# A change to a kernel

A Trainium2 kernel in raw Bass. Each change is traced through the code before it is run; then its result is given, and at the end why.

## The inputs

From the reference program:

~~~python
kernel_name = 'mk_gnn_resnorm_d4_gnn_r8_66adf8'
~~~

The reference program's inputs, by name, type and shape:

~~~text
x: float32 [6250, 64]
src: int32 [206250]
dst: int32 [206250]
edge_attr_16: float32 [206250, 16]
edge_attr_64: float32 [206250, 64]
edge_weight: float32 [206250]
L0_gnn_emb_ea: float32 [16, 64]
L0_gnn_Wl0: float32 [64, 64]
L0_gnn_bl0: float32 [64]
L0_gnn_Wr0: float32 [64, 64]
L0_gnn_Wl1: float32 [64, 64]
L0_gnn_bl1: float32 [64]
L0_gnn_Wr1: float32 [64, 64]
L0_gnn_Wl2: float32 [64, 64]
L0_gnn_bl2: float32 [64]
L0_gnn_Wr2: float32 [64, 64]
L1_gnn_W1_0: float32 [64, 64]
L1_gnn_W2_0: float32 [64, 64]
L1_gnn_W1_1: float32 [64, 64]
L1_gnn_W2_1: float32 [64, 64]
L3_gnn_W1: float32 [64, 64]
L3_gnn_as1: float32 [8, 8]
L3_gnn_ad1: float32 [8, 8]
L3_gnn_b1: float32 [64]
L3_gnn_W2: float32 [64, 64]
L3_gnn_as2: float32 [8, 8]
L3_gnn_ad2: float32 [8, 8]
L3_gnn_b2: float32 [64]
L3_gnn_W3: float32 [64, 64]
L3_gnn_as3: float32 [8, 8]
L3_gnn_ad3: float32 [8, 8]
L3_gnn_b3: float32 [64]
~~~

## The kernel

This version passes the check below. Parts that the changes do not touch are left out, as marked.

~~~python
import itertools
import numpy as np
import concourse.bass as bass
from concourse import mybir
from concourse.alu_op_type import AluOpType as ALU
from contextlib import ExitStack
F32 = mybir.dt.float32
B16 = mybir.dt.bfloat16
I32 = mybir.dt.int32
ACT = mybir.ActivationFunctionType
AX = mybir.AxisListType.X
N, E, D, EA, H, C = 6250, 206250, 64, 16, 8, 8
P = 128
# ... lines 14 to 21 left out
WIN = 32
SUB = P // H
NSUB = WIN // SUB
R = 3
# ... lines 26 to 32 left out
TS = NP // P
GB = 4
SL = 112
MW = 120
NBK = 46
PC = 4
NPC = TS // PC
# ... lines 40 to 50 left out
NGC = TS // GC
assert TS == PC * NPC and TS == GC * NGC and NG == PARTS * PART and 2 * NG <= 512
# ... lines 53 to 62 left out
        self.handle, self.base = handle, 0
# ... lines 64 to 67 left out
def due(count):
    return not isinstance(count, int) or count > 0
class Chain:
    def __init__(self, engine, sem):
        self.engine, self.sem, self.n, self.offset, self.per = engine, sem, 0, 0, 0
# ... lines 73 to 84 left out
def build(nc, A, out):
    ctx = ExitStack()
    with ctx:
# ... lines 88 to 95 left out
        bins = dram("bins", ((NBK * SL + GB * GE) * TS, PW))
        adj = dram("adj", (NBK, P, TS * MW))
# ... lines 98 to 180 left out
        far_hot, cells, pays = lay(xT[:], [(RR, PC * MW), (RR, PC * PW), (RR, PC * PW)])
        near, turned, adj_out, attr64, attr_first, attr_bin = lay(work[:], [
            (R, PC * SLW // 2), (R, PC * P), (R, PC * MW), (R, G * D), (R, P), (GB, P)])
        near_later, attr_later, parts_later = lay(work[:], [(RR, PC * SLW // 2), (RR, P), (3, TS * D // 2)])
# ... lines 185 to 198 left out
        blocks = lay(work[:], [(NGC, GC * MW)])[0] + lay(xT[:], [(NGC, GC * MW)])[0]
        NBL = len(blocks)
# ... lines 201 to 211 left out
        both = spare_y[:, 0:GT * (TS + GT)].rearrange("p (j n) -> p j n", n=TS + GT)
# ... lines 213 to 230 left out
        scores = ctx.enter_context(nc.psum_tensor("scores", [P, 1024], F32))
        scores2 = ctx.enter_context(nc.psum_tensor("scores2", [P, 1024], F32))
        bank = {i: ctx.enter_context(nc.psum_tensor(f"bank{i}", [P, 512], F32)) for i in [4, 5, 6, 7]}
        bank[0], bank[1], bank[2], bank[3] = scores2[:, 0:512], scores2[:, 512:1024], scores[:, 0:512], scores[:, 512:1024]
# ... lines 235 to 251 left out
        s_attr64 = [sem(f"wide_attributes_loaded{i}") for i in range(R)]
# ... lines 253 to 259 left out
        names = ["bad_counted", "bad_summed", "ids_split", "bins_hot", "bins_counted", "meta_ready", "ranked", "slot_ready", "bin_ea_ready", "pay_ready",
                 "spread", "near_ready", "fetched", "joined", "cells_ready", "far_hot_ready", "weighed", "turned_ready", "adj_ready",
                 "adj_out_ready", "cells_summed", "accumulated", "auxsel_ready",
                 "rows_free", "ea_ready", "sum_ready", "aux_ready", "sel_ready", "pre_ready", "msg_ready", "acc_done",
                 "auxacc_done", "rep_ready", "scores_ready", "cols_ready", "far_ready", "max_done",
# ... lines 265 to 270 left out
        earlier = work[:, R * GE:R * GE + P]
# ... lines 272 to 281 left out
        with nc.Block() as block:
# ... lines 283 to 300 left out
            def _(ve):
# ... lines 302 to 322 left out
                link.mark(nc.vector.tensor_scalar(blockbase[:], counts[:, 0:NBK], float(SL * TS), None, ALU.mult))
# ... lines 324 to 347 left out
                link(nc.vector.tensor_scalar(clamped, placed, 1.0, float(MW), ALU.max, ALU.min))
# ... lines 349 to 406 left out
        def further(engine, group, window=None, closing=None, whole=0, opening=None):
# ... lines 408 to 439 left out
        def sum_further(name, table, attr, aux):
            n_load = 1 + attr + aux
            width = D + 1 if aux else D
            with nc.Block() as block:
# ... lines 444 to 467 left out
                def _(pe):
# ... lines 469 to 473 left out
                    def window(g, k, start):
# ... lines 475 to 480 left out
                        for j in range(G):
                            last = nc.tensor.matmul(bank[3][0:width, 0:WIN], msg[0][:, j, 0:width], sel[0][:, j, :],
# ... lines 483 to 486 left out
                def _(ve):
                    nc.vector.memset(shift[:], 0.0).then_inc(f_done.handle, 1)
                    def cleared():
                        settle(ve, nc.vector.memset(accT[0:width, :], 0.0))
# ... lines 491 to 505 left out
                    def window(g, k, start):
# ... lines 507 to 510 left out
                        w = accT[0:width, ds(start, WIN)]
                        settle(ve, nc.vector.tensor_tensor(w, w, bank[3][0:width, 0:WIN], ALU.add))
# ... lines 513 to 518 left out
        def gat_further(name):
            with nc.Block() as block:
# ... lines 521 to 571 left out
                def _(ac):
                    def group(g):
                        ac.wait_ge(f_rows.handle, (g + 1) * 16 * G)
                        ac.sem_inc(s_passed.handle, 1)
                        nc.scalar.activation(rep[:].rearrange("p j (a h) -> p j a h", h=H),
                                             bc(rows[0][:, :, D:ROW], [P, G, SUB, H], 2), ACT.Copy
                                             ).then_inc(f_rep.handle, 1)
                    def window(g, k, start):
# ... lines 580 to 588 left out
                        nc.scalar.activation(avm[:], bank[6][0:WIN, 64:64 + 2 * H], ACT.Copy).then_inc(token_scalar_tensor.handle, 1)
# ... lines 590 to 624 left out
                        a = auxT[0:H, ds(start, WIN)]
                        nc.vector.tensor_copy(adw[:], a)
                        settle(ve, nc.vector.tensor_tensor(U[:, 0, :], m, a, ALU.add))
                        settle(ve, nc.vector.tensor_tensor(m, m, bank[6][0:H, 0:WIN], ALU.max))
                        settle(ve, nc.vector.tensor_tensor(U[:, 1, :], m, a, ALU.add))
                        settle(ve, nc.vector.scalar_tensor_tensor(V[:], U[:], SLOPE, U[:], ALU.mult, ALU.max))
                        nc.vector.tensor_tensor(dif[:], V[:, 0, :], V[:, 1, :], ALU.subtract).then_inc(token_vector_tensor.handle, 1)
                        ve.wait_ge(token_tensor_vector.handle, 1)
                        ve.sem_clear(token_tensor_vector.handle)
                        ed = bank[4][:, 0:G * 2 * H].rearrange("p (j v) -> p j v", v=2 * H)
                        settle(ve, nc.vector.tensor_tensor(z[:], rows[0][:, :, D:ROW], ed[:, :, 0:H], ALU.add))
                        settle(ve, nc.vector.scalar_tensor_tensor(z[:], z[:], SLOPE, z[:], ALU.mult, ALU.max))
                        settle(ve, nc.vector.tensor_tensor(z[:], z[:], ed[:, :, H:2 * H], ALU.subtract))
                        nc.vector.tensor_scalar(z[:], z[:], 0.0, None, ALU.min).then_inc(token_vector_scalar.handle, 1)
                        ve.wait_ge(token_scalar_vector.handle, 1)
                        ve.sem_clear(token_scalar_vector.handle)
                        nc.vector.tensor_tensor(msg[0][:, :, 0:D].rearrange("p j (h c) -> p j h c", c=C),
                                                     rows[0][:, :, 0:D].rearrange("p j (h c) -> p j h c", c=C),
                                                     bc(msg[0][:, :, D:ROW], [P, G, H, C], 3), ALU.mult).then_inc(token_vector_tensor.handle, 1)
                        ve.wait_ge(token_tensor_vector.handle, 1)
                        ve.sem_clear(token_tensor_vector.handle)
                        w = accT[0:ROW, ds(start, WIN)]
                        settle(ve, nc.vector.tensor_tensor(w, w, bank[5][0:ROW, 64:64 + WIN], ALU.mult))
                        settle(ve, nc.vector.tensor_tensor(w, w, bank[5][0:ROW, 0:WIN], ALU.add))
                    def closing(g):
                        nc.vector.memset(base_col[:], 0.0).then_inc(f_done.handle, 1)
                    further(ve, group, window, closing)
        def over_blocks(body, B):
            for b in range(UB):
                body(b, b, 0)
            def rest(fori):
                for b in range(UB, B):
                    body(b, b % UB, b // UB)
            return rest
        def after(b, u, it, n):
            return b + n, (u + n) % UB, it + (u + n) // UB
        def laps(per, u, it, j, ring):
            k = per * u + j
            return k % ring, it * (per * UB // ring) + k // ring
        def wait(engine, *pairs):
            some = [(s, c) for s, c in pairs if due(c)]
            for s, c in some:
                engine.wait_ge(s.handle, s.at(c))
            if any(not isinstance(c, int) for s, c in some):
                engine.sem_inc(s_passed.handle, 1)
        def sage_pass(name, table, nodes, B, per, first_pass=False):
            g0, n1 = GB * B, NG - GB * B
            width = D + 1 if first_pass else D
            attr_ring = attr_first if first_pass else attr_later
            AR = len(attr_ring)
            ea_banks = [bank[0]] if first_pass else [bank[0], bank[1]]
            at_plain = [5] if first_pass else [2, 8]
            at_sums = 8
            flush = [0, 3, 7, 12] if first_pass else [3, 7, 12]
            add_at = 2 if first_pass else 4
            plain_after = 0 if first_pass else 1
            at_bin = [1, 4, 7, 10]
            at_aux = [2, 4, 6, 9, 11]
            assert len(at_plain) == per and 0 < n1 - per * B and (per == 1 or not first_pass) and (n1 - per * B == 1 or not first_pass)
            spares = n1 - per * B
            pieces = NPC * B
            cellf = [c.rearrange("p (k w) -> p k w", w=PW) for c in cells]
# ... lines 687 to 698 stand in the diff
                return (per + 1) * b + j - (max(0, b - B) if isinstance(b, int) else 0)
            def spare_spot(k):
                return (*after(B - 1, (B - 1) % UB, (B - 1) // UB, 1 + k // per), k % per)
            def spot(b, u, it, i, n):
                return (*after(b, u, it, (i + n) // NPC), (i + n) % NPC)
            def binned_ahead(b):
                return first_pass and not (isinstance(b, int) and b + LEAD >= B)
            with nc.Block() as block:
                @block.sync
                def _(sp):
                    def plain_loads(b, u, it, j):
                        n = per * b + j
                        a, lap = laps(per, u, it, j, AR)
                        wait(sp, (q["ea_ready"], n - AR + 1))
                        sp.dma_start(attr_ring[a][0:G * EA, :], A["attr16"][ds(n + g0, 1), :, :].rearrange("o k e -> (o k) e")
                                     ).then_inc(s_attr[a].handle, 16)
                    def source_load(b, u):
                        wait(sp, (q["ids_split"], b - 1))
                        sp.dma_start(ids[u % 2][:], A["src_cols"][:, ds(GT * b, GT)]).then_inc(s_ids[u % 2].handle, 16)
                    def bin_load(b, r):
                        m = GB * b + r
                        wait(sp, (q["bin_ea_ready"], m - GB + 1))
                        sp.dma_start(attr_bin[r][0:G * EA, :], A["attr16"][ds(m, 1), :, :].rearrange("o k e -> (o k) e")
                                     ).then_inc(s_attr_bin[r].handle, 16)
                    def aux_load(b, u, it, j):
                        g = (GB + per) * b + j
                        s, lap = laps(GB + per, u, it, j, R)
                        wait(sp, (q["aux_ready"], g - R + 1))
                        sp.dma_start(attr64[s], A["attr64"][ds(g, 1), :, :].rearrange("o p f -> (o p) f")
                                     ).then_inc(s_attr64[s].handle, 16)
                    def near_load(b, u, it, i):
                        qn = NPC * b + i
                        s, lap = laps(NPC, u, it, i, RR)
                        wait(sp, (q["fetched"], qn - RR + 1))
                        sp.dma_start(near_later[s], near_table[ds(b, 1), :, i * PC * SLW:(i + 1) * PC * SLW].rearrange("o p f -> (o p) f")
                                     ).then_inc(s_row[s].handle, 16)
                    def near_keep(b, u, it, i):
                        qn = NPC * b + i
                        s, lap = laps(NPC, u, it, i, R)
                        wait(sp, (q["near_ready"], qn + 1))
                        sp.dma_start(near_table[ds(b, 1), :, i * PC * SLW:(i + 1) * PC * SLW].rearrange("o p f -> (o p) f"), near[s]
                                     ).then_inc(s_row_kept[s].handle, 16)
                    def body(b, u, it):
                        ahead = after(b, u, it, LEAD)
                        for i in range(NPC):
                            if first_pass:
                                near_keep(b, u, it, i)
                            elif not (isinstance(b, int) and NPC * b + i + RR >= pieces):
                                near_load(*spot(b, u, it, i, RR))
                            if first_pass:
# ... lines 749 to 753 left out
                                if i in at_aux:
                                    aux_load(b, u, it, at_aux.index(i))
                            if i in at_plain and not (isinstance(b, int) and b == B - 1):
# ... lines 757 to 767 left out
                    for j in range(per):
# ... lines 769 to 780 left out
                def _(po):
                    def scatter(b, u):
                        for r in range(GB):
                            m = GB * b + r
                            wait(po, (q["pay_ready"], m + 1), (q["slot_ready"], b + 1),
                                 *([(s_blank[u % 2], half(u, b))] if r == 0 else []))
                            for j in range(G):
                                nc.gpsimd.indirect_dma_start(bins, bass.IndirectOffsetOnAxis(slots[u % 2][:, r * G + j:r * G + j + 1], 0),
                                                             binf[r][:, j, :], None).then_inc(s_binned[r].handle, 16)
                    def half(u, b):
                        return 16 * (b // 2 + 1) if isinstance(b, int) else 8 * (b - u % 2) + 16
                    def gather(b, u, it, j):
                        n = per * b + j
                        s, lap = laps(per, u, it, j, RR)
                        wait(po, (q["rows_free"], n - RR + 1))
                        for k in range(G):
                            nc.gpsimd.indirect_dma_start(rows[s][:, k, 0:D], None, table,
                                                         bass.IndirectOffsetOnAxis(listed_of(n + g0, k), 0)
                                                         ).then_inc(s_rows[s].handle, 16)
                    def body(b, u, it):
                        for j in range(per):
                            gather(b, u, it, j)
                        if binned_ahead(b):
                            scatter(b + LEAD, u + LEAD)
                    if first_pass:
                        for b in range(LEAD):
                            scatter(b, b)
                    for b in range(B):
                        body(b, b % UB, b // UB)
                    for k in range(spares):
                        gather(*spare_spot(k))
                @block.tensor
                def _(pe):
                    def spread_cells(qn, b, u, it, i):
                        s, lap = laps(NPC, u, it, i, RR)
                        wait(pe, (s_pays[s], 16 * lap + 16), (q["near_ready"], qn - 1))
                        for c in range(PC):
                            last = nc.tensor.matmul(spread[(NPC * u + i) % 2][:, c * SL:(c + 1) * SL], lo16[s][:, c, :].broadcast_to([SL, P]),
                                                    ident16[0:SL, 0:SL], start=True, stop=True)
                        last.then_inc(q["spread"].handle, 1)
                    def fetch(qn, b, u, it, i):
                        k = NPC * u + i
                        s, lap = laps(NPC, u, it, i, RR)
                        found = near[k % R] if first_pass else near_later[s]
                        wait(pe, (q["near_ready"], qn + 1) if first_pass else (s_row[s], 16 * lap + 16), (q["joined"], qn - JR + 1))
                        for c in range(PC):
                            for n, part_of in enumerate(nodes):
                                last = nc.tensor.matmul(joint[k % JR][0:SLW, c * D:(c + 1) * D], found[:, c * SLW:(c + 1) * SLW],
                                                        part_of[:, i * PC + c, :], start=n == 0, stop=n == 2)
# ... lines 830 to 838 stand in the diff
                        qn, k = NPC * b + i, NPC * u + i
                        wait(pe, (q["cells_ready"], qn + 1), (q["far_hot_ready"], qn + 1),
                             *([(q["accumulated"], (per + 1) * (b - SR + 1))] if i == 0 else []))
                        for c in range(PC):
                            last = nc.tensor.matmul(sums[u % SR][0:width, 0:MW], cellf[k % RR][0:SL, c, 0:width],
                                                    far_hot[k % RR][0:SL, c * MW:(c + 1) * MW],
                                                    start=i == 0 and c == 0, stop=i == NPC - 1 and c == PC - 1)
                        last.then_inc(q["cells_summed"].handle, 1)
                    def spot_before(b, u, it, i):
                        return (b, u, i - 1) if i else (*after(b, u, it, -1)[:2], NPC - 1)
                    def plain_ea(b, u, it, j):
                        n = per * b + j
                        a, lap = laps(per, u, it, j, AR)
                        wait(pe, (s_attr[a], 16 * lap + 16), (q["rows_free"], n - len(ea_banks) + 1),
                             *([(q["pay_ready"], GB * (b + LEAD) + 2 if binned_ahead(b) else GB * B)] if first_pass else []))
                        nc.tensor.matmul(ea_banks[n_of(u, j) % len(ea_banks)][:, 0:G * D], attr_ring[a][0:G * EA, :], emb[:], start=True, stop=True
                                         ).then_inc(q["ea_ready"].handle, 1)
                    def n_of(u, j):
                        return per * u + j
                    def plain_sums(b, u, it, j):
                        n = per * b + j
                        s, lap = laps(per, u, it, j, RR)
                        wait(pe, (q["msg_ready"], n + 1), (q["sel_ready"], n + 1),
                             (q["accumulated"], acc_of(b, j) - (1 if j == 0 and not (isinstance(b, int) and b > B) else 0)))
                        for c in range(G):
                            last = nc.tensor.matmul(plain_sum, msg[s % R][:, c, 0:width], sel[s % R][:, c, :],
                                                    start=c == 0, stop=c == G - 1)
                        last.then_inc(q["sum_ready"].handle, 1)
                    def plain_before(b, u, it, j):
                        return (b, u, it, j - 1) if j else (*after(b, u, it, -1), per - 1)
                    def two_before(b, u, it, i):
                        return (b, u, i - 2) if i > 1 else (*after(b, u, it, -1)[:2], NPC + i - 2)
                    def plain_event(b, u, it, j):
                        plain_ea(b, u, it, j)
                        if not (first_pass or isinstance(b, int) and b == 0 and j == 0):
                            plain_sums(*plain_before(b, u, it, j))
                    def bin_event(b, u, r):
                        m = GB * b + r
                        if r == 0:
                            wait(pe, (q["pay_ready"], m), (q["bins_counted"], b + 1))
                            nc.tensor.matmul(rank_sum, earlier16[:], in_bins[:], start=True, stop=True).then_inc(q["ranked"].handle, 1)
                        wait(pe, (s_attr_bin[r], 16 * (b + 1)), (q["pay_ready"], m),
                             *([(q["slot_ready"], b + 1)] if r == 1 else []), *([(q["rows_free"], b - LEAD + 1)] if r == 2 else []))
                        nc.tensor.matmul(bank[0][:, 0:G * D], attr_bin[r][0:G * EA, :], emb[:], start=True, stop=True
                                         ).then_inc(q["bin_ea_ready"].handle, 1)
                    def aux_event(b, u, it, j):
                        g = (GB + per) * b + j
                        s, lap = laps(GB + per, u, it, j, R)
                        wait(pe, (s_attr64[s], 16 * lap + 16), (q["auxsel_ready"], g + 1), (q["auxacc_done"], g))
                        k = (GB + per) * u + j
                        for c in range(G):
                            last = nc.tensor.matmul(aux_sum, attr64[s][:, c * D:(c + 1) * D], aux_sel[k % 2][:, c, :],
                                                    start=c == 0, stop=c == G - 1)
                        last.then_inc(q["aux_ready"].handle, 1)
                    def body(b, u, it):
                        ahead = after(b, u, it, LEAD)
                        for i in range(NPC):
                            qn, k = NPC * b + i, NPC * u + i
                            if first_pass and not (isinstance(b, int) and qn + 2 >= pieces):
                                spread_cells(qn + 2, *spot(b, u, it, i, 2))
                            fetch(qn, b, u, it, i)
                            if first_pass:
                                if i in at_bin and binned_ahead(b):
                                    bin_event(ahead[0], ahead[1], at_bin.index(i))
                                if i in at_aux:
                                    aux_event(b, u, it, at_aux.index(i))
                            if i in at_plain:
                                plain_event(b, u, it, at_plain.index(i))
                            if first_pass and i == at_sums:
                                plain_sums(b, u, it, 0)
                            begun = isinstance(b, int) and b == 0
                            if first_pass and not (begun and i < 2):
                                adjacency(*two_before(b, u, it, i))
                            if i in flush:
                                n = flush.index(i)
                                for k in range(flush[n - 1] if n else 0, i + 1):
                                    if n == 0 and k == 0 and begun:
                                        continue
                                    if n and k == flush[n - 1]:
                                        continue
                                    add_cells(*spot_before(b, u, it, k))
                    if first_pass:
                        for b in range(LEAD):
                            for r in range(GB):
                                bin_event(b, b, r)
                        spread_cells(0, 0, 0, 0, 0)
                        spread_cells(1, 0, 0, 0, 1)
                    over_blocks(body, B)(pe.Fori)
                    if first_pass:
                        adjacency(B - 1, (B - 1) % UB, NPC - 2)
                        adjacency(B - 1, (B - 1) % UB, NPC - 1)
                    add_cells(B - 1, (B - 1) % UB, NPC - 1)
                    end = after(B - 1, (B - 1) % UB, (B - 1) // UB, 1)
                    for k in range(spares):
                        plain_event(*spare_spot(k))
                    if first_pass:
                        aux_event(*end, 0)
                    plain_sums(*spare_spot(spares - 1))
                @block.vector
                def _(ve):
                    link = Chain(ve, s_ve)
                    ready_further(ve)
                    def near_cells(qn, b, u, it, i):
                        k = NPC * u + i
                        s, lap = laps(NPC, u, it, i, R)
                        wait(ve, (q["spread"], qn + 1), (q["fetched"], qn - R + 1), (s_row_kept[s], 16 * lap))
                        nc.vector.tensor_scalar(near[k % R].rearrange("p (c m) -> p c m", m=SLW)[:, :, 0:SL], spread[k % 2][:, 0:PC * SL].rearrange("p (c m) -> p c m", m=SL), part1[:], None, ALU.is_equal).then_inc(q["near_ready"].handle, 1)
                    def far_cells(qn, s, lap):
                        wait(ve, (s_pays[s], 16 * lap + 16), (q["cells_summed"], qn - RR + 1), *([(q["adj_ready"], qn - RR + 1)] if first_pass else []))
                        nc.vector.tensor_tensor(far_hot[s][0:SL, :].rearrange("p (c m) -> p c m", m=MW), bc(counts[0:SL, 1:MW + 1], [SL, PC, MW], 1),
                                                bc(payf[s][0:SL, :, D + 1], [SL, PC, MW], 2), ALU.is_equal).then_inc(q["far_hot_ready"].handle, 1)
                    def join(qn, k, s):
                        wait(ve, (q["fetched"], qn + 1), (q["cells_summed"], qn - RR + 1))
                        nc.vector.tensor_tensor(cellf[s][0:SL, :, 0:D], joint[k % JR][0:SL, 0:PC * D].rearrange("p (c d) -> p c d", d=D),
                                                payf[s][0:SL, :, 0:D], ALU.add).then_inc(q["joined"].handle, 1)
                    def turned_cells(qn, k, s):
                        wait(ve, (q["adj_ready"], qn - R + 1))
                        nc.vector.tensor_tensor(turned[k % R][0:SL, :].rearrange("p (c m) -> p c m", m=P), bc(counts[0:SL, 1:P + 1], [SL, PC, P], 1),
                                                bc(payf[s][0:SL, :, D], [SL, PC, P], 2), ALU.is_equal).then_inc(q["turned_ready"].handle, 1)
                    def add_block(b, u):
                        base = ve.value_load(first_i[0:1, ds(GB * b, 1)], min_val=0, max_val=N)
                        w = accT[0:width, ds(base, MW)]
                        wait(ve, (q["cells_summed"], NPC * (b + 1)), (q["accumulated"], (per + 1) * (b + 1) - 1))
                        nc.vector.tensor_tensor(w, w, sums[u % SR][0:width, 0:MW], ALU.add).then_inc(q["accumulated"].handle, 1)
                    def plain_add(b, u, it, j):
                        n = per * b + j
                        s, lap = laps(per, u, it, j, RR)
# ... lines 966 to 968 left out
                        wait(ve, (s_rows[s], 16 * G * (lap + 1)), (q["ea_ready"], n + 1))
                        nc.vector.tensor_tensor(msg[s % R][:, :, 0:D], rows[s][:, :, 0:D],
                                                ea_banks[(per * u + j) % len(ea_banks)][:, 0:G * D].rearrange("p (j d) -> p j d", d=D), ALU.add
                                                ).then_inc(q["rows_free"].handle, 1)
                    def plain_accumulate(b, u, it, j):
                        n = per * b + j
                        s, lap = laps(per, u, it, j, RR)
                        base = ve.value_load(first_i[0:1, ds(n + g0, 1)], min_val=0, max_val=N)
                        w = accT[0:width, ds(base, WIN)]
                        wait(ve, (q["sum_ready"], n + 1), (q["accumulated"], acc_of(b, j)))
                        nc.vector.tensor_tensor(w, w, plain_sum, ALU.add).then_inc(q["accumulated"].handle, 1)
                    def plain_event(b, u, it, j):
# ... lines 981 to 983 left out
                        elif not (first_pass or isinstance(b, int) and b == 0):
                            plain_accumulate(*after(b, u, it, -1), per - 1)
                    LINKS = 6 + 3 + 3
                    def split(b, u):
                        link.offset = LINKS * b
                        wait(ve, (s_ids[u % 2], 16 * (b // 2 + 1) if isinstance(b, int) else 8 * (b - u % 2) + 16), (q["ranked"], b))
# ... lines 990 to 1016 left out
                    def aux_event(b, u, it, j):
                        g, k = (GB + per) * b + j, (GB + per) * u + j
                        wait(ve, (q["aux_ready"], g - 1))
                        nc.vector.tensor_tensor(aux_sel[k % 2][:], bc(iota[:], [P, G, WIN], 1), bc(drel[:, ds(g, 1), :].rearrange("p o j -> p (o j)"), [P, G, WIN], 2),
                                                ALU.is_equal).then_inc(q["auxsel_ready"].handle, 1)
                    def aux_accumulate(g):
                        base = ve.value_load(first_i[0:1, ds(g, 1)], min_val=0, max_val=N)
                        w = auxT[D:P, ds(base, WIN)]
                        wait(ve, (q["aux_ready"], g + 1), (q["auxacc_done"], g))
                        nc.vector.tensor_tensor(w, w, aux_sum, ALU.add).then_inc(q["auxacc_done"].handle, 1)
                    def body(b, u, it):
                        ahead = after(b, u, it, LEAD)
                        for i in range(NPC):
                            qn, k = NPC * b + i, NPC * u + i
                            s, lap = laps(NPC, u, it, i, RR)
                            if i == add_at and not (isinstance(b, int) and b == 0):
                                add_block(*after(b, u, it, -1)[:2])
                            far_cells(qn, s, lap)
# ... lines 1035 to 1039 left out
                            if first_pass and i + 1 in at_aux:
                                aux_event(b, u, it, at_aux.index(i + 1))
                            if first_pass and i - 1 in at_aux:
                                aux_accumulate((GB + per) * b + at_aux.index(i - 1))
                            if i - plain_after in at_plain:
                                plain_event(b, u, it, at_plain.index(i - plain_after))
                            if first_pass and i == at_sums + 1:
                                plain_accumulate(b, u, it, 0)
                            join(qn, k, s)
                            if first_pass:
                                turned_cells(qn, k, s)
                                if not (isinstance(b, int) and qn + 2 >= pieces):
                                    near_cells(qn + 2, *spot(b, u, it, i, 2))
                    if first_pass:
                        nc.vector.tensor_tensor(sooner, bc(counts[:, 0:GT], [P, GT, GT], 1), bc(counts[:, 0:GT], [P, GT, GT], 2), ALU.is_lt)
                        for b in range(LEAD):
                            split(b, b)
                            place(b, b)
                    if first_pass:
                        near_cells(0, 0, 0, 0, 0)
                        near_cells(1, 0, 0, 0, 1)
                    over_blocks(body, B)(ve.Fori)
                    end = after(B - 1, (B - 1) % UB, (B - 1) // UB, 1)
                    plain_event(*end, 0)
                    add_block(B - 1, (B - 1) % UB)
                    if first_pass:
                        aux_event(*end, 0)
                        aux_accumulate(NG - 1)
                    for k in range(1, spares):
                        plain_add(*spare_spot(k))
                        plain_accumulate(*spare_spot(k - 1))
                    plain_accumulate(*spare_spot(spares - 1))
                @block.scalar
                def _(ac):
                    def blank(b, u):
                        wait(ac, (s_blank[u % 2], 16 * (b // 2) if isinstance(b, int) else 8 * (b - u % 2)))
                        width8 = TS * PW // 8
                        ac.dma_start(stored[ds(b, 1), :, :].rearrange("o p (c f) -> (o p) c f", c=8),
                                     bc(zeros[0:SL, 0:width8], [SL, 8, width8], 1)).then_inc(s_blank[u % 2].handle, 16)
                    def weigh(qn, k, s):
                        wait(ac, (q["turned_ready"], qn + 1))
                        for c in range(PC):
                            w = turned[k % R][0:SL, c * P:(c + 1) * P]
                            last = nc.scalar.activation(w, w, ACT.Copy, scale=payf[s][0:SL, c, D + 2:D + 3])
                        last.then_inc(q["weighed"].handle, 1)
                    def cells_load(b, u, it, i):
                        qn = NPC * b + i
                        s, lap = laps(NPC, u, it, i, RR)
                        if first_pass and i == 0:
                            wait(ac, *[(s_binned[r], 16 * G * (b + 1)) for r in range(GB)])
                        wait(ac, (q["weighed" if first_pass else "joined"], qn - RR + 1))
                        ac.dma_start(pays[s][0:SL, :], stored[ds(b, 1), :, i * PC * PW:(i + 1) * PC * PW].rearrange("o p f -> (o p) f")
                                     ).then_inc(s_pays[s].handle, 16)
                    def rectify(qn, s):
                        wait(ac, (q["joined"], qn + 1))
                        nc.scalar.activation(cellf[s][0:SL, :, 0:D], cellf[s][0:SL, :, 0:D], ACT.Relu).then_inc(q["cells_ready"].handle, 1)
                    def keep(b, u, it, i):
# ... lines 1097 to 1103 stand in the diff
                        m = GB * b + r
                        wait(ac, (q["bin_ea_ready"], m + 1), (s_binned[r], 16 * G * b), (q["meta_ready"], b + 1))
                        nc.scalar.activation(binf[r][:, :, 0:D], bank[0][:, 0:G * D].rearrange("p (j d) -> p j d", d=D), ACT.Copy)
                        nc.scalar.activation(binf[r][:, :, D:PW], meta[u % 2][:, r * G:(r + 1) * G, :], ACT.Copy).then_inc(q["pay_ready"].handle, 1)
                    def plain_event(b, u, it, j):
                        n = per * b + j
                        s, lap = laps(per, u, it, j, RR)
                        wait(ac, (q["rows_free"], n + 1))
                        nc.scalar.activation(msg[s % R][:, :, 0:D], msg[s % R][:, :, 0:D], ACT.Relu).then_inc(q["msg_ready"].handle, 1)
                    def body(b, u, it):
                        ahead = after(b, u, it, LEAD)
                        if first_pass and not (isinstance(b, int) and b + LEAD + 1 >= B):
                            blank(b + LEAD + 1, u + LEAD + 1)
                        for i in range(NPC):
                            qn, k = NPC * b + i, NPC * u + i
                            s, lap = laps(NPC, u, it, i, RR)
                            if first_pass and i in at_bin and binned_ahead(b):
                                pack(ahead[0], ahead[1], at_bin.index(i))
                            if i - plain_after in at_plain:
                                plain_event(b, u, it, at_plain.index(i - plain_after))
                            rectify(qn, s)
                            if first_pass:
                                weigh(qn, k, s)
                                if i > 1:
                                    keep(b, u, it, i - 2)
                                elif not (isinstance(b, int) and b == 0):
                                    keep(*after(b, u, it, -1), NPC + i - 2)
                            if not (isinstance(b, int) and qn + RR >= pieces):
                                cells_load(*spot(b, u, it, i, RR))
                    if first_pass:
                        for b in range(LEAD + 1):
                            blank(b, b)
                        for b in range(LEAD):
                            for r in range(GB):
                                pack(b, b, r)
                    for i in range(RR):
                        cells_load(0, 0, 0, i)
                    over_blocks(body, B)(ac.Fori)
                    end = after(B - 1, (B - 1) % UB, (B - 1) // UB, 1)
                    if first_pass:
                        keep(*after(*end, -1), NPC - 2)
                        keep(*after(*end, -1), NPC - 1)
                    for k in range(spares):
                        plain_event(*spare_spot(k))
                    if first_pass:
                        for i in range(R):
                            ac.wait_ge(s_kept[i].handle, s_kept[i].at(16 * slot_total(i, R, pieces)))
            for s in range(RR):
# ... lines 1152 to 1157 left out
            for x in (["spread", "near_ready"] if first_pass else []) + ["fetched", "joined", "cells_ready", "far_hot_ready", "cells_summed"]:
# ... lines 1159 to 1161 left out
            q["accumulated"].done(n1 + B)
# ... lines 1163 to 1169 left out
        def overflow():
            with nc.Block() as block:
                @block.vector
                def _(ve):
                    link = Chain(ve, s_ve)
                    link(nc.vector.tensor_reduce(bad[:, 0:1], maxrank[:], AX, ALU.max))
                    nc.vector.tensor_scalar(bad16[:], bad[:, 0:1], float(SL), None, ALU.is_ge).then_inc(q["bad_counted"].handle, 1)
# ... lines 1177 to 1186 left out
        def gin_pass(name, table, nodes):
# ... lines 1188 to 1190 left out
            plain_sum = bank[7][0:D, 0:WIN]
            with nc.Block() as block:
                @block.gpsimd
                def _(po):
                    def gather(n, s, lap):
# ... lines 1196 to 1203 left out
                def _(ac):
                    def load(b, u, it):
                        for i in range(NGC):
                            s, lap = laps(NGC, u, it, i, NBL)
                            wait(ac, (q["cells_summed"], NGC * b + i - NBL + 1))
                            ac.dma_start(blocks[s], adj[ds(b, 1), :, i * GC * MW:(i + 1) * GC * MW].rearrange("o p f -> (o p) f")
# ... lines 1210 to 1212 left out
                def _(pe):
                    def plain_sums(n, s):
                        wait(pe, (q["msg_ready"], n + 1), (q["sel_ready"], n + 1),
                             (q["accumulated"], 2 * n - 1))
                        for c in range(G):
                            last = nc.tensor.matmul(plain_sum, msg[s % R][:, c, 0:D], sel[s % R][:, c, :],
                                                    start=c == 0, stop=c == G - 1)
                        last.then_inc(q["sum_ready"].handle, 1)
                    def body(b, u, it):
                        for i in range(NGC):
                            s, lap = laps(NGC, u, it, i, NBL)
                            wait(pe, (s_block[s], 16 * lap + 16), *([(q["accumulated"], 2 * (b - 1))] if i == 0 else []))
                            for c in range(GC):
                                last = nc.tensor.matmul(sums[u % 2][0:D, 0:MW], nodes[:, i * GC + c, :], blocks[s][:, c * MW:(c + 1) * MW],
                                                        start=i == 0 and c == 0, stop=i == NGC - 1 and c == GC - 1)
                            last.then_inc(q["cells_summed"].handle, 1)
                        if not (isinstance(b, int) and b == 0):
# ... lines 1230 to 1234 left out
                def _(ve):
                    ready_further(ve)
                    def plain_add(n, s, lap):
# ... lines 1238 to 1240 left out
                        wait(ve, (s_rows[s], 16 * G * (lap + 1)))
# ... lines 1242 to 1244 left out
                    def accumulate(n, s):
                        base = ve.value_load(first_i[0:1, ds(n + g0, 1)], min_val=0, max_val=N)
                        w = accT[0:D, ds(base, WIN)]
                        wait(ve, (q["sum_ready"], n + 1), (q["accumulated"], 2 * n))
                        nc.vector.tensor_tensor(w, w, plain_sum, ALU.add).then_inc(q["accumulated"].handle, 1)
                    def add_block(b, u):
                        base = ve.value_load(first_i[0:1, ds(GB * b, 1)], min_val=0, max_val=N)
                        w = accT[0:D, ds(base, MW)]
                        wait(ve, (q["cells_summed"], NGC * (b + 1)), (q["accumulated"], 2 * b + 1))
                        nc.vector.tensor_tensor(w, w, sums[u % 2][0:D, 0:MW], ALU.add).then_inc(q["accumulated"].handle, 1)
                    def body(b, u, it):
                        plain_add(b, u, it)
                        if not (isinstance(b, int) and b == 0):
# ... lines 1258 to 1271 left out
            q["accumulated"].done(n1 + B)
# ... lines 1273 to 1282 left out
        def by_tile(b, width=D):
            return b[:, 0:TC * width].rearrange("p (t d) -> p t d", d=width)
        def to_nodes(b, src, rhs, width):
            for t in range(TC):
                last = nc.tensor.matmul(b[:, t * width:(t + 1) * width], src[:, t * P:(t + 1) * P], rhs,
# ... lines 1288 to 1319 left out
        def sage_dense(i):
            last_one = i == 2
            with nc.Block() as block:
# ... lines 1323 to 1397 left out
                def _(ac):
                    if i == 0:
                        nc.scalar.activation(auxT[0:1, :], accT[D:D + 1, :], ACT.Copy).then_inc(q["kept"].handle, 1)
                        ac.wait_ge(q["kept"].handle, q["kept"].at(1))
                        for c in range(NCH):
                            ac.wait_ge(q["back_ready"].handle, q["back_ready"].at(c + 1))
                            nc.scalar.activation(chunk(accT, HI, c), flat(turns_out[c % 2][HI, :]), ACT.Copy).then_inc(q["kept"].handle, 1)
# ... lines 1405 to 1408 left out
                    def middle(c):
                        ac.wait_ge(q["rest_ready"].handle, q["rest_ready"].at(c + 1))
                        nc.scalar.activation(Y_parts[1][:, c * TC:(c + 1) * TC, :], rests[c % 3], ACT.Copy).then_inc(q["middle_ready"].handle, 1)
                    for c in range(NCH):
                        if last_one:
                            root(ac, c + 1)
                        else:
                            ac.wait_ge(q["tile_ready"].handle, q["tile_ready"].at(c + 1))
                            nc.scalar.activation(Y_parts[0][:, c * TC:(c + 1) * TC, :], Y[:, c * TC:(c + 1) * TC, :], ACT.Copy
# ... lines 1418 to 1493 left out
        def attend_act(ac, c):
            ac.wait_ge(q["scored"].handle, q["scored"].at(c + 1))
            nc.scalar.activation(chunk(xT, slice(0, H), c), flat(score_of[c % 2][D:D + H, :]), ACT.Copy)
            nc.scalar.activation(chunk(auxT, slice(0, H), c), flat(score_of[c % 2][D + 32:D + 32 + H, :]), ACT.Copy
# ... lines 1498 to 1511 left out
        def gin_dense1():
            with nc.Block() as block:
# ... lines 1514 to 1575 left out
                def _(ac):
                    def back(c):
# ... lines 1578 to 1580 left out
                        nc.scalar.activation(xbufs[c % 2], bank[3][LO, :], ACT.Copy).then_inc(q["x_ready"].handle, 1)
# ... lines 1582 to 1705 left out
        def gat_pass(name):
# ... lines 1707 to 1709 left out
            def real(g):
                return not isinstance(g, int) or 0 <= g < NG
# ... lines 1712 to 1722 left out
            with nc.Block() as block:
# ... lines 1724 to 1796 left out
                def _(ac):
# ... lines 1798 to 1817 left out
                    def repeat(g, s, it):
# ... lines 1819 to 1821 left out
                        nc.scalar.activation(reps[s % 2].rearrange("p j (a h) -> p j a h", h=H),
                                             bc(rows[s][:, :, D:ROW], [P, G, SUB, H], 2), ACT.Copy
# ... lines 1824 to 2022 left out
~~~

## The check

Each version is built for the chip and then run in the instruction-level simulator with its race detector on. The run must end, and the outputs must be finite and agree with the reference within bounds. A version can fail by a data race, a semaphore race, a deadlock, NaN or inf, wrong values, a read of memory that it has not written, or a refusal by the build. The simulator fills memory that was never written with NaN and refuses most reads of bytes that still belong to an earlier tile.

## Change 1, to the kernel above

~~~diff
--- before.py
+++ after.py
@@ -687,12 +687,12 @@
             payf = [c.rearrange("p (k w) -> p k w", w=PW) for c in pays]
             lo16 = [c.bitcast(B16).rearrange("p (k w) -> p k w", w=2 * PW)[0:SL, :, 2 * D + 1:2 * D + 2] for c in pays]
             binf = [c.rearrange("p (j w) -> p j w", w=PW) for c in pay]
-            spread, adj_sum = [bank[2], bank[1]], bank[4]
-            joint = [bank[3]] if first_pass else [bank[3], bank[4], bank[2]]
+            spread, adj_sums = [bank[2], bank[1]], [bank[4], bank[7]]
+            joint = [bank[3], bank[6]] if first_pass else [bank[3], bank[4], bank[2]]
             sums = [bank[5]] if first_pass else [bank[5], bank[7]]
             JR, SR = len(joint), len(sums)
-            plain_sum = bank[6][0:width, 0:WIN]
-            aux_sum = bank[7][D:P, 0:WIN]
+            plain_sum = bank[3][0:width, 2 * P:2 * P + WIN] if first_pass else bank[6][0:width, 0:WIN]
+            aux_sum = bank[3][D:P, 3 * P:3 * P + WIN]
             rank_sum = bank[0][:, G * D:G * D + TS]
             stored = bins[0:NBK * SL * TS, :].rearrange("(b p t) w -> b p (t w)", p=SL, t=TS)
             def acc_of(b, j):
@@ -830,9 +830,9 @@
                         last.then_inc(q["fetched"].handle, 1)
                     def adjacency(b, u, i):
                         qn, k = NPC * b + i, NPC * u + i
-                        wait(pe, (q["weighed"], qn + 1), (q["far_hot_ready"], qn + 1), (q["adj_out_ready"], qn))
+                        wait(pe, (q["weighed"], qn + 1), (q["far_hot_ready"], qn + 1), (q["adj_out_ready"], qn - 1))
                         for c in range(PC):
-                            last = nc.tensor.matmul(adj_sum[:, c * MW:(c + 1) * MW], turned[k % R][0:SL, c * P:(c + 1) * P],
+                            last = nc.tensor.matmul(adj_sums[k % 2][:, c * MW:(c + 1) * MW], turned[k % R][0:SL, c * P:(c + 1) * P],
                                                     far_hot[k % RR][0:SL, c * MW:(c + 1) * MW], start=True, stop=True)
                         last.then_inc(q["adj_ready"].handle, 1)
                     def add_cells(b, u, i):
@@ -1097,7 +1097,7 @@
                         qn = NPC * b + i
                         s, lap = laps(NPC, u, it, i, R)
                         wait(ac, (q["adj_ready"], qn + 1), (s_kept[s], 16 * lap))
-                        nc.scalar.activation(adj_out[s], adj_sum[:, 0:PC * MW], ACT.Copy).then_inc(q["adj_out_ready"].handle, 1)
+                        nc.scalar.activation(adj_out[s], adj_sums[(NPC * u + i) % 2][:, 0:PC * MW], ACT.Copy).then_inc(q["adj_out_ready"].handle, 1)
                         wait(ac, (q["adj_out_ready"], qn + 1))
                         ac.dma_start(adj[ds(b, 1), :, i * PC * MW:(i + 1) * PC * MW].rearrange("o p f -> (o p) f"), adj_out[s]).then_inc(s_kept[s].handle, 16)
                     def pack(b, u, r):
~~~

### Trace

1. The diff, in order.
 - Hunk 1a: `adj_sum` (bank 4) becomes `adj_sums = [bank[4], bank[7]]`.
 - Hunk 1b: the first-pass `joint` grows from `[bank[3]]` to `[bank[3], bank[6]]`, so `JR` goes from 1 to 2 there. The later passes keep three banks.
 - Hunk 1c: the first-pass `plain_sum` moves from bank 6, columns 0:32, to bank 3, partitions 0:65, columns 256:288.
 - Hunk 1d: `aux_sum` moves from bank 7, partitions 64:128, columns 0:32, to bank 3, partitions 64:128, columns 384:416.
 - Hunk 2: `adjacency` waits for `adj_out_ready` at qn-1 instead of qn, and writes `adj_sums[k % 2]`.
 - Hunk 3: `keep` reads `adj_sums[(NPC * u + i) % 2]`.

2. Operand legality. `joint` uses columns 0:PC*D = 0:256, `plain_sum` 256:288 and `aux_sum` 384:416, so no bytes overlap within the 512 columns of bank 3. `aux_sum` still starts at partition 64, and `plain_sum` at partition 0. The `adjacency` output is 4*120 = 480 columns and fits bank 7. The `to_vector` style of operand is unchanged: one PSUM input and one SBUF input in each add. (The adds meant are `plain_accumulate`, `aux_accumulate` and `join`.) No illegal operand appears.

3. `adj_sums` ring. Does the weaker wait let a bank be overwritten before it is copied out? `adjacency(0)` writes bank 4 and `adjacency(1)` bank 7, with the waits at -1 and 0 not due. `adjacency(2)` writes bank 4 and waits for `adj_out_ready` >= 1, which `keep(0)` gives after reading bank 4. `adjacency(qn)` waits for qn-1, met when `keep(qn-2)` has finished. `keep(qn)` waits for `adj_ready` >= qn+1. While PE writes one bank, ACT reads at most the other. With NPC = 13 (the flush list ends at 12), k = 13u+i must keep its parity when u wraps. `spread[(NPC * u + i) % 2]` already alternates by this index with waits in qn, so an even UB is what that code requires; the definition of UB is left out. This hunk is sound, and bank 7 has lost its former user `aux_sum`.

4. `joint` ring. `fetch` waits `(q["joined"], qn - JR + 1)` = qn-1, and `join` reads `joint[k % JR]`. `fetch(2)` goes to bank 3 and waits for joined >= 1, so `join(0)` is done. `fetch(3)` goes to bank 6 and waits for joined >= 2. Against its own reader the ring closes, and bank 6 no longer holds `plain_sum`.

5. Accumulation bits in bank 3. A start matmul clears the bits of the whole bank in the quadrants it touches. Could it fall inside another open group? On PE, `fetch` issues start to stop for each c (three matmuls), `plain_sums` issues its G matmuls together, and `aux_event` likewise. The Trainium skill states that matmuls start and complete in program order. No group is open when another starts, and only bits are cleared, not data. The values are safe here.

6. Bank 3 now has three tensors that PE writes and VectorE reads. Is `aux_sum` ordered against `join`? Take b = 0, u = 0, i = 2, so k = 2.
 PE runs `fetch(2, ...)` into `joint[0]`, bank 3, and its last matmul raises `fetched` to 3. Then `if i in at_aux: aux_event(...)` runs, since 2 is in `[2, 4, 6, 9, 11]`. Its waits are `s_attr64[0]` >= 16, `auxsel_ready` >= 1 and `auxacc_done` >= 0.
 `auxsel_ready` = 1 comes from VectorE at i = 1 (`i + 1 in at_aux`), before `join(1)`. The attribute load is a DMA on sync, gated only by `aux_ready`. None of the three waits mentions `joined`.

7. The other side at the same point. VectorE at i = 2 runs `far_cells(2)`, then `join(2, 2, s)`, which waits for `fetched` >= 3 and reads `joint[0][0:SL, 0:256]`, bank 3, partitions 0:112. `fetched` reaches 3 immediately before PE goes on to the aux matmuls, which write bank 3, partitions 64:128. `join` does not wait for `aux_ready`, and `aux_event` does not wait for `joined`. Its `cells_summed` wait concerns earlier pieces. VectorE lines 1035 to 1039 are left out; they cannot add a wait to the printed PE event, though a wait there, on the reader's own queue, could still order the read. So the write and the read are likely unordered, in one bank and in quadrants 2 and 3.

8. Could disjoint columns excuse it? The Trainium skill says a PE write and a VectorE read of one bank and quadrant collide even at different columns, with an error and wrong reads. The kernel guards for this itself: `bin_event` at r = 1 waits for `slot_ready` before writing bank 0 columns 0:256, although `rank_sum` lies beyond them. Before the change, bank 3 had `joint` alone and banks 6 and 7 isolated the sums, so no such wait was needed.

9. A middle trip of the same fault, with `plain_sum`. At u = 0, i = 8, k = 8, `fetch(8)` fills bank 3, then `plain_sums(0, 0, 0, 0)` at `i == at_sums` writes columns 256:288. Its waits are `msg_ready`, `sel_ready` and `accumulated`, so `join(8)` can still be reading bank 3. Where `sel_ready` is raised is left out, but its `plain_event` comes at i = 5 on VectorE, well before `join(8)`.

10. The reverse direction. `plain_accumulate(b, u, it, 0)` reads bank 3 on VectorE at i = 9. PE at i = 10, k = 10, runs `fetch(10)` into bank 3 once joined >= 9, that is after `join(8)`, which precedes the accumulate on VectorE. The accumulate read and the fetch write are therefore unordered too. For aux, g = 0 is read at VectorE i = 3 before `join(3)`; `fetch(4)` into bank 3 needs only `join(2)`. The same gap again.

11. Later trips and ends. For odd u the parity flips (13u + i), so the aux events at i = 9 and 11 meet even k in place of 2, 4 and 6; some event clashes in every block. After the loop, the final `aux_event(*end, 0)` and `plain_sums` share bank 3 while the last `join` may be pending, again without a `joined` wait. The later passes keep bank 6 for `plain_sum` and do not use `aux_sum`.

12. Weighing. The ring changes for `adj_sums` and `joint` close, values and counts stay consistent, and no wait becomes unmeetable. The first fault is in the first block: the aux matmuls after `fetch(2)` against `join(2)` in bank 3, with no semaphore between them. The forecast is a report of a PSUM bank conflict by the race detector; a pass remains possible only if the detector looks at bytes alone.

Verdict before the run: it fails with a data race (chance of passing: 10 in 100).

### Result

The version failed with a data race.

~~~text
PsumBankConflict: PSUM bank conflict (core 0): DVE READ(scores) and the earlier PE WRITE(scores) both use PSUM bank 1, partitions 64-95, and nothing orders them: the earlier instruction is PE instruction #80 and engine DVE is only synchronized with PE instructions through #73.
Prior Instruction I-7844 :  PE Matmult out=[dt.float32@scores_set+66432:[[1024, 64], [1, 32]]] in=[dt.float32@scratch_set+2096:[[3104, 128], [1, 32]], dt.float32@work_set+4128:[[8064, 128], [1, 64]]] start_tensor_calc=False stop_tensor_calc=True tile_size=(128, 64) tile_position=(0, 64)  update:S[aux_ready]++1
Current Instruction I-31390 : DVE TensorTensor wait:S[fetched]>=3 out=[dt.float32@xT_set+3424:[[6656, 112], [68, 4], [1, 64]]] in=[dt.float32@scores_set+512:[[1024, 112], [1, 256]], dt.float32@xT_set+5056:[[6656, 112], [68, 4], [1, 64]]] op=AluOpType.add  update:S[joined]++1
~~~

## Trying a fix

Steps 6 and 7: the PE write to partitions 64-95 with `update:S[aux_ready]++1` is `aux_event` after `fetch(2)`; the DVE read with `wait:S[fetched]>=3` is `join(2)`. Hunks 1c and 1d need waits both ways, covering steps 9 to 11 and the final `plain_sums` against `aux_accumulate(NG - 1)`.

~~~diff
--- before.py
+++ after.py
@@ -823,5 +823,7 @@
                         s, lap = laps(NPC, u, it, i, RR)
                         found = near[k % R] if first_pass else near_later[s]
-                        wait(pe, (q["near_ready"], qn + 1) if first_pass else (s_row[s], 16 * lap + 16), (q["joined"], qn - JR + 1))
+                        wait(pe, (q["near_ready"], qn + 1) if first_pass else (s_row[s], 16 * lap + 16), (q["joined"], qn - JR + 1),
+                             *([(q["auxacc_done"], (GB + per) * b + len([a for a in at_aux if a < i]))] if first_pass and k % JR == 0 else []),
+                             *([(q["accumulated"], acc_of(b, 0) + 1)] if first_pass and k % JR == 0 and i > at_sums else []))
                         for c in range(PC):
                             for n, part_of in enumerate(nodes):
@@ -856,9 +858,10 @@
                     def n_of(u, j):
                         return per * u + j
-                    def plain_sums(b, u, it, j):
+                    def plain_sums(b, u, it, j, joins=0):
                         n = per * b + j
                         s, lap = laps(per, u, it, j, RR)
                         wait(pe, (q["msg_ready"], n + 1), (q["sel_ready"], n + 1),
-                             (q["accumulated"], acc_of(b, j) - (1 if j == 0 and not (isinstance(b, int) and b > B) else 0)))
+                             (q["accumulated"], acc_of(b, j) - (1 if j == 0 and not (isinstance(b, int) and b > B) else 0)),
+                             (q["joined"], joins))
                         for c in range(G):
                             last = nc.tensor.matmul(plain_sum, msg[s % R][:, c, 0:width], sel[s % R][:, c, :],
@@ -882,8 +885,8 @@
                         nc.tensor.matmul(bank[0][:, 0:G * D], attr_bin[r][0:G * EA, :], emb[:], start=True, stop=True
                                          ).then_inc(q["bin_ea_ready"].handle, 1)
-                    def aux_event(b, u, it, j):
+                    def aux_event(b, u, it, j, joins):
                         g = (GB + per) * b + j
                         s, lap = laps(GB + per, u, it, j, R)
-                        wait(pe, (s_attr64[s], 16 * lap + 16), (q["auxsel_ready"], g + 1), (q["auxacc_done"], g))
+                        wait(pe, (s_attr64[s], 16 * lap + 16), (q["auxsel_ready"], g + 1), (q["auxacc_done"], g), (q["joined"], joins))
                         k = (GB + per) * u + j
                         for c in range(G):
@@ -902,9 +905,9 @@
                                     bin_event(ahead[0], ahead[1], at_bin.index(i))
                                 if i in at_aux:
-                                    aux_event(b, u, it, at_aux.index(i))
+                                    aux_event(b, u, it, at_aux.index(i), qn + 1)
                             if i in at_plain:
                                 plain_event(b, u, it, at_plain.index(i))
                             if first_pass and i == at_sums:
-                                plain_sums(b, u, it, 0)
+                                plain_sums(b, u, it, 0, qn + 1)
                             begun = isinstance(b, int) and b == 0
                             if first_pass and not (begun and i < 2):
@@ -933,5 +936,6 @@
                         plain_event(*spare_spot(k))
                     if first_pass:
-                        aux_event(*end, 0)
+                        aux_event(*end, 0, pieces)
+                        wait(pe, (q["auxacc_done"], NG))
                     plain_sums(*spare_spot(spares - 1))
                 @block.vector
~~~

The sums now follow the current join, and each fetch into bank 3 follows earlier sum reads, so both directions are closed while both rings keep two banks. The new risk is deadlock. The message offsets give RR = 6, so VectorE at i = 12 needs seven summed cells, exactly what the flush at 7 supplies. Left-out VectorE waits in the block body remain the main doubt, with register use second. Chance of passing: 80 in 100.

The patched version passed the check.

The patched version passed, not run on a chip. It cures the fault and keeps both two-bank rings. It adds more order than needed: each in-loop sum waits for the current `join` even when that reads bank 6, where only `aux_event` at i = 9 has use for it. That gives up this overlap. The try says that its waits cover step 11, but that step's "last `join` may be pending" is false: `add_cells` already waits for `cells_ready`. No run tested the waits one by one. The forecast leaves VectorE waits in left-out lines as a doubt.

## Why change 1 failed

The deciding rule is in the message and in the Trainium skill's page "PSUM — Partial Sum Buffer": TensorE and VectorE must be kept apart by bank and 32-partition quadrant, whichever columns they use. Before the change `joint` had bank 3 alone in the first pass, with the sums in banks 6 and 7. By that page an overlap raises `PSUM_COLLISION` and mostly spoils the read, so a chip would be harmed whenever the two overlap (not run).

The trace in hindsight. Steps 6 and 7 decided it.

False in step 8: "bank 0 columns 0:256". The write is `0:G * D`. G is left out, but if #73 is the last matmul of `fetch(2)`, #74 to #80 are seven aux matmuls, so likely G = 7 and 0:448.

False in step 11: "while the last `join` may be pending". Before that `aux_event`, PE runs `add_cells(B - 1, (B - 1) % UB, NPC - 1)`, which waits for `cells_ready`; `rectify` raises it only after `joined`. What was open there is the final `plain_sums` against `aux_accumulate(NG - 1)`, which the step does not name.

Too narrow in step 11: it counts only the events that meet an even k. At an odd k, such as `aux_event` at i = 9 for u = 0, `fetch(9)` has waited only for `join(7)`, so `join(8)` may still be reading bank 3. Against `join(8)` the sum needs `joined` >= qn there, which the patch's qn + 1 includes; qn alone would not be enough, since `plain_accumulate` at VectorE i = 9 reads bank 3, partition 64 included, after `join(8)` and before `join(9)`.

Too strong in step 6: the attribute load is "gated only by `aux_ready`". On sync it also stands behind `near_keep` for qn = 2, which waits for `near_ready` >= 3. VectorE raises that at i = 0, before `join` for qn = 2, so the pair stays unordered.

Step 3 rested on an unprinted UB, step 9 partly on an unprinted `sel_ready`. The conflicts of steps 9 and 10 were never reported by a run, which stopped at the first; the patched version has waits against them. The doubt in step 12 is settled: between TensorE and VectorE in PSUM, the detector goes by bank and 32-partition quadrant, not bytes.

To carry over. When a change packs a PSUM result into the spare columns of a bank that another engine reads, check for a wait in both directions between each TensorE write there and each read of the other tensors, by bank and quadrant rather than by column.
